# A change to a kernel

A Trainium2 kernel in Tile. Each change is traced through the code before it is run; then its result is given, and at the end why.

## The inputs

From the reference program:

~~~python
kernel_name = 'mk_prb_d1_jaxref_r8_0d6f52'
_drawn_inputs = setup_inputs
def setup_inputs(seed: int=0):
    np.random.seed(seed)
    _w = jnp.asarray
    def _L0_attn_setup():
        import jax, jax.numpy as jnp
        import numpy as np
        DIM_IN, DIM_K, DIM_V, N_QUERY = (128, 128, 128, 8)
        def _kaiming_uniform(key, shape):
            fan_in = shape[-2] if len(shape) > 1 else shape[-1]
            gain = 1.0 / np.sqrt(3.0)
            bound = gain * np.sqrt(3.0 / fan_in)
            return jax.random.uniform(key, shape, jnp.float32, -bound, bound)
        key = jax.random.key(seed)
        kx, kq, kk, kv, ko = jax.random.split(key, 5)
        x = jax.random.normal(kx, (4, 256, DIM_IN), dtype=jnp.float32)
        proj_q = _kaiming_uniform(kq, (N_QUERY, DIM_IN, DIM_K))
        proj_k = _kaiming_uniform(kk, (DIM_IN, DIM_K))
        proj_v = _kaiming_uniform(kv, (DIM_IN, DIM_V))
        proj_o = _kaiming_uniform(ko, (N_QUERY, DIM_IN, DIM_V))
        return {'x': x, 'proj_q': proj_q, 'proj_k': proj_k, 'proj_v': proj_v, 'proj_o': proj_o}
    _L0_attn_in = _L0_attn_setup()
    def _L0_ffn_setup():
        import jax, jax.numpy as jnp
        import numpy as np
        A, M, H = (4, 128, 128)
        E, N = (8, 512)
        key = jax.random.key(seed)
        kx, k1, k2 = jax.random.split(key, 3)
        x = jax.random.normal(kx, (A, M, H), dtype=jnp.float32)
        w1 = jax.random.normal(k1, (E, H, N), dtype=jnp.float32) * 0.02
        w2 = jax.random.normal(k2, (E, N, H), dtype=jnp.float32) * 0.02
        return {'x': x, 'w1': w1, 'w2': w2}
    _L0_ffn_in = _L0_ffn_setup()
    _d = {'L0_attn_x': _L0_attn_in['x'], 'L0_attn_proj_q': _L0_attn_in['proj_q'], 'L0_attn_proj_k': _L0_attn_in['proj_k'], 'L0_attn_proj_v': _L0_attn_in['proj_v'], 'L0_attn_proj_o': _L0_attn_in['proj_o'], 'L0_ffn_w1': _L0_ffn_in['w1'], 'L0_ffn_w2': _L0_ffn_in['w2']}
    _x0 = _d['L0_attn_x']
    _d['L0_attn_x'] = jax.random.normal(jax.random.fold_in(jax.random.key(seed), 1), (8, 1024, 128), dtype=_x0.dtype)
    del _x0
    return _d
def setup_inputs(seed=0):
    import zlib
    import numpy as np
    out = dict(_drawn_inputs(seed))
    spreads = {}
    factors = {}
    for name, (base, spread) in spreads.items():
        noise = np.random.default_rng([zlib.crc32(name.encode()), seed]).standard_normal(out[name].shape)
        drawn = base * np.exp(spread * noise) if base else spread * noise
        out[name] = jnp.asarray(drawn.astype(out[name].dtype))
    for name, factor in factors.items():
        out[name] = (out[name] * factor).astype(out[name].dtype)
    return out
~~~

## The kernel

This version passes the check below.

~~~python
from contextlib import ExitStack
import concourse.bass as bass
import concourse.tile as tile
from concourse import act_sets, mybir
from concourse.bass import ts
from concourse.masks import make_identity
from concourse._compat import with_exitstack
F32 = mybir.dt.float32
AF = mybir.ActivationFunctionType
ALU = mybir.AluOpType
AX = mybir.AxisListType
PSUM = bass.MemoryType.PSUM
@with_exitstack
def kernel_body(
    ctx: ExitStack,
    tc: tile.TileContext,
    x: bass.AP,
    proj_q: bass.AP,
    proj_k: bass.AP,
    proj_v: bass.AP,
    proj_o: bass.AP,
    w1: bass.AP,
    w2: bass.AP,
    out: bass.AP,
):
    nc = tc.nc
    ctx.enter_context(tc.manual_schedule())
    P = 128
    HP = P // 2
    EPS = 1e-5
    EXP_AND_LN = [s.name for s in act_sets.SETS].index("natural_log_exp_and_others")
    B, S, D = x.shape
    H = proj_q.shape[0]
    NE, _, NF = w1.shape
    NB = S // P
    GN = 4
    GS = GN * P
    NFC = NF // P
    Q = 32
    NQ = P // Q
    HC = NB // 2
    assert D == P and S == 2 * GS and NB == 2 * GN and NF == GS and H == 2 * GN
    assert NE * NFC == 32 and 2 <= B <= 8
    NS = B * H * NB
    LAG = 12
    const = ctx.enter_context(tc.tile_pool(name="const", bufs=1))
    batch = ctx.enter_context(tc.tile_pool(name="batch", bufs=2))
    late = ctx.enter_context(tc.tile_pool(name="late", bufs=1))
    rows = ctx.enter_context(tc.tile_pool(name="rows", bufs=3))
    work = ctx.enter_context(tc.tile_pool(name="work", bufs=2))
    small = ctx.enter_context(tc.tile_pool(name="small", bufs=4))
    ps_sc = ctx.enter_context(tc.tile_pool(name="ps_sc", bufs=2, space=PSUM))
    ps_acc = ctx.enter_context(tc.tile_pool(name="ps_acc", bufs=1, space=PSUM))
    def blocks(t):
        return t.rearrange("p (c d) -> p c d", d=P)
    def slot(name):
        return ps_sc.tile([P, S], F32, tag="sc", name=name)
    banks, pwf = [0], []
    def both_halves(dst, lhsT, rhs, start=True, stop=True):
        for half in range(2):
            r = ts(half, HP)
            nc.tensor.matmul(dst[r], lhsT=lhsT[:, r], rhs=rhs, start=start, stop=stop)
    def bank(name):
        banks[0] = (banks[0] + 1) % (3 if pwf else 4)
        return ps_acc.tile([P, GS], F32, tag=f"acc{banks[0]}", name=name)
    xs, xns, xnTs, qTs, vfs = {}, {}, {}, {}, {}
    def chunked(t):
        return t.rearrange("(c p) d -> p c d", p=P)
    def rows_tile(name):
        return rows.tile([P, NB, D], F32, tag="rows", name=name)
    def load_rows(b):
        xns[b] = rows_tile(f"xn_{b}")
        nc.sync.dma_start(xns[b], chunked(x[b]))
    def row_pieces(t, b, parts):
        if b == 0:
            per = t.rearrange("(r c q) d -> r q c d", r=NQ, q=Q)
            return [(ts(r, Q), slice(0, NB), per[r]) for r in range(NQ)]
        n = NB // parts
        order = range(parts) if b < B - 1 else reversed(range(parts))
        return [(slice(0, P), ts(k, n), chunked(t)[:, ts(i, n)]) for k, i in enumerate(order)]
    def load_x(b):
        xs[b] = late.tile([P, NB, D], F32, tag="x", name=f"x_{b}")
        for p, c, r in row_pieces(x[b], b, 1 if b < B - 1 else 2):
            nc.sync.dma_start(xs[b][p, c], r)
    def scratch(tag, size, pool=work, bufs=None):
        return pool.tile([P, size], F32, tag=tag, name=f"scratch_{tag}", bufs=bufs)
    TURNED = NQ * NB * Q * GN
    VF = GN * 7 * HC * HP
    s_q = scratch("turned", TURNED)
    wk, wq = s_q[:, :P], blocks(s_q[:, P : P + H * P])
    wkT = s_q[:, (H + 1) * P : (H + 2) * P]
    wqT = blocks(s_q[:, (H + 2) * P : (2 * H + 2) * P])
    wkqT = blocks(s_q[:, (H + 1) * P : (H + 3) * P])
    s_v = scratch("vf", VF, batch)
    wv, wo = s_v[:, :P], blocks(s_v[:, P : P + H * P])
    wvT = s_v[:, (H + 1) * P : (H + 2) * P]
    woT = blocks(s_v[:, (H + 2) * P : (2 * H + 2) * P])
    w1_turned = s_v[:, (2 * H + 2) * P : (2 * H + 2 + NE * NFC) * P]
    w1s = scratch("g0", TURNED)
    w2s = [blocks(scratch("f", TURNED // 2)) for _ in range(2)]
    nc.scalar.dma_start(wk, proj_k)
    nc.scalar.dma_start(wq[:, :1], proj_q[:1].rearrange("h d k -> d h k"))
    x_0 = late.tile([P, NB, D], F32, tag="x", name="x_0")
    for i in range(GN):
        nc.sync.dma_start(x_0[:, ts(i, 2)], chunked(x[0])[:, ts(i, 2)])
        if i == 1:
            nc.sync.dma_start(wq[:, 1:], proj_q[1:].rearrange("h d k -> d h k"))
    nc.sync.dma_start(wv, proj_v)
    nc.sync.dma_start(wo, proj_o.rearrange("h d v -> d h v"))
    nc.sync.dma_start(w1s.rearrange("p (e n) -> p e n", e=NE), w1.rearrange("e h n -> h e n"))
    for w, e in zip(w2s, (slice(0, NE // 2), slice(NE // 2, NE))):
        nc.sync.dma_start(
            w.rearrange("p (e c) h -> p e c h", c=NFC),
            w2[e].rearrange("e (c p) h -> p e c h", p=P),
        )
    idle = late.tile([P, GS], F32, tag="diff", name="idle")
    nc.gpsimd.memset(idle, 0.0)
    ident = const.tile([P, P], F32, tag="ident", name="ident")
    make_identity(nc, ident)
    eps = const.tile([P, 1], F32, tag="eps", name="eps")
    nc.gpsimd.memset(eps, EPS)
    warm = const.tile([P, 1], F32, tag="warm", name="warm")
    nc.scalar.add_instruction(
        mybir.InstLoadActFuncSet(
            name=nc.get_next_instruction_name(), act_func_set_id=EXP_AND_LN, ins=[], outs=[]
        )
    )
    nc.scalar.activation(warm, eps, AF.Exp)
    lo, hi = slice(0, HP), slice(HP, P)
    wqk = const.tile([P, H, P], F32, tag="wqk", name="wqk")
    wvo = const.tile([P, H, P], F32, tag="wvo", name="wvo")
    wf = const.tile([P, P], F32, tag="wf", name="wf")
    spread = const.tile([P, 3 * HP], F32, tag="spread", name="spread")
    moments = const.tile([P, B, NB, 2], F32, tag="moments", name="moments")
    rstd = const.tile([P, B, NB], F32, tag="rstd", name="rstd")
    def transposed(dst, srcs, name, copy):
        pt = blocks(bank(name))
        for c, src in enumerate(srcs):
            nc.tensor.transpose(pt[:, c, :], src, ident)
        copy(dst, pt[:, : len(srcs), :])
    def wqk_product(first, n):
        pt = blocks(bank(f"pwqk_{first}"))
        if first == 0:
            nc.tensor.matmul(pt[:, 0, :], lhsT=wqT[:, 0, :], rhs=wkT, start=True, stop=True)
        else:
            for c in range(n):
                both_halves(pt[:, c, :], wqT[:, first + c, :], wkT)
        nc.scalar.copy(wqk[:, first : first + n, :], pt[:, :n, :])
    def wvo_product(g):
        pt = bank(f"pwvo_{g}")
        both_halves(pt, wvT, woT[:, ts(g, GN), :])
        nc.scalar.copy(wvo[:, ts(g, GN), :], blocks(pt))
    wfT = s_v[:, :P]
    w1T = w1s.rearrange("p (j r i a) -> p j r i a", j=2, r=NQ, a=Q)
    def turn_w1(k):
        j, first = k // 2, k % 2 * NB
        src = w1s.rearrange("p (i k q) -> p i k q", k=NQ, q=Q)[:, ts(k, NB)]
        dst = w1_turned.rearrange("p (j k i a) -> p j i k a", j=2, k=NQ, a=Q)
        nc.vector.transpose(dst[:, j, first : first + NB], src)
    def move_w1(j):
        n = NE * NFC * Q // 2
        for r in range(NQ):
            for k in range(NQ):
                nc.sync.dma_start(
                    w1s[ts(k, Q), ts(j * NQ + r, n)], w1_turned[ts(r, Q), ts(j * NQ + k, n)]
                )
    def ffn_weights(k):
        if k == 0:
            pwf.append(ps_acc.tile([P, GS], F32, tag="acc3", name="pwf"))
        n = NE * NFC
        for i in range(8 * k, 8 * k + 8):
            w2_i = w2s[2 * i // n][:, i % (n // 2)]
            both_halves(pwf[0][:, :P], w2_i, w1T[:, 2 * i // n, :, i % (n // 2), :], i == 0, i == n - 1)
        if k == 3:
            nc.scalar.copy(wfT, pwf.pop()[:, :P])
    def row_stats(src, b, chunks):
        st = small.tile([P, len(chunks), 6], F32, tag="st", name=f"st_{b}_{chunks[0]}")
        for i, c in enumerate(chunks):
            nc.vector.bn_stats(st[:, i, :], src[:, c, :])
            nc.vector.bn_aggr(moments[:, b, c, :], st[:, i, :])
        rs = rstd[:, b, chunks[0] : chunks[-1] + 1]
        nc.scalar.activation(rs, moments[:, b, chunks[0] : chunks[-1] + 1, 1], AF.Ln, bias=eps)
        nc.scalar.activation(rs, rs, AF.Exp, scale=-0.5)
    def normalize(b, src, engine, chunks):
        for c in chunks:
            engine.tensor_scalar(
                xns[b][:, c, :],
                src[:, c, :],
                moments[:, b, c, 0:1],
                rstd[:, b, c : c + 1],
                ALU.subtract,
                ALU.mult,
            )
    turned_rows = {}
    def turn_rows(b):
        turned_rows[b] = rows_tile(f"xnt_{b}").rearrange("p a b -> p (a b)")
        nc.vector.transpose(
            turned_rows[b].rearrange("p (k c q) -> p c k q", k=NQ, q=Q),
            xns.pop(b).rearrange("p c (k q) -> p c k q", q=Q),
        )
    def move_rows(b, r):
        if r == 0:
            xnTs[b] = batch.tile([P, S], F32, tag="xnT", name=f"xnT_{b}")
        n = S // NQ
        for k in range(NQ):
            dst, src = xnTs[b][ts(k, Q)], turned_rows[b][ts(r, Q), ts(k, n)]
            if b < B - 1:
                nc.sync.dma_start(dst[:, ts(r, n)], src)
            else:
                dst = dst.rearrange("p (c r q) -> p r c q", r=NQ, q=Q)[:, r]
                nc.sync.dma_start(dst, src.rearrange("p (c q) -> p c q", q=Q))
        if r == NQ - 1:
            del turned_rows[b]
    def xn_t_pair(k, copy):
        if k == 0:
            xnTs[0] = batch.tile([P, S], F32, tag="xnT", name="xnT_0")
        pt = bank(f"pxn_0_{k}")
        for c in range(2):
            nc.tensor.transpose(pt[:, ts(c, P)], xns[0][:, 2 * k + c, :], ident)
        copy(xnTs[0][:, ts(k, 2 * P)], pt[:, : 2 * P])
    def queries(u, first=0, last=S, copy=nc.scalar.copy):
        b, h = divmod(u, H)
        if first == 0:
            qTs[u] = work.tile([P, S], F32, tag="qT", name=f"qT_{u}")
        n = last - first
        pq = slot(f"pq_{u}") if n == S else bank(f"pq_{u}_{first}")
        for c in range(0, n, GS):
            w = min(GS, n - c)
            both_halves(pq[:, c : c + w], wqk[:, h, :], xnTs[b][:, first + c : first + c + w])
        copy(qTs[u][:, first:last], pq[:, :n])
    def values(s, c):
        b, k = divmod(s, 2)
        if c == 0:
            vfs[s] = batch.tile([P, GN, 7, HC, HP], F32, tag="vf", name=f"vf_{s}")
        vf = vfs[s]
        if s == 0:
            pv = [bank(f"pv_{s}_{c}_{g}") for g in range(2)]
        else:
            both = slot(f"pv_{s}_{c}")
            pv = [both[:, ts(g, GS)] for g in range(2)]
        for g in range(2):
            both_halves(pv[g], xnTs[b][:, ts(c + g * HC, P)], wvo[:, ts(k, GN), :])
        v1, v2 = (t.rearrange("p (h j x) -> p h j x", h=GN, j=2) for t in pv)
        b11, b21, b22, t4, t1, t2, t3 = (vf[:, :, f, c] for f in range(7))
        b12 = t1
        nc.scalar.copy(vf[:, :, 0:5:4, c], v1)
        nc.scalar.copy(vf[:, :, 1:3, c], v2)
        nc.gpsimd.tensor_sub(t3, b22, b12)
        nc.gpsimd.tensor_sub(t1, b12, b11)
        nc.gpsimd.tensor_sub(t2, b22, t1)
        nc.gpsimd.tensor_sub(t4, b21, t2)
    sums, es, turned, g0s, g1s, f1s, f4s = {}, {}, {}, {}, {}, {}, {}
    pls = {}
    def logits_half(i, g):
        u, n = divmod(i, NB)
        if g == 0:
            pls[i] = slot(f"pl_{i}")
        both_halves(
            pls[i][:, ts(g, GS)], qTs[u][:, ts(n, P)], xnTs[u // H][:, ts(g, GS)]
        )
    def exponents(i):
        pl = pls.pop(i)
        nmax = small.tile([P, 1], F32, tag="nmax", name=f"nmax_{i}")
        nc.vector.reduce_max(nmax, pl, AX.X, negate=True)
        sums[i] = small.tile([P, 1], F32, tag="sums", name=f"sums_{i}")
        es[i] = work.tile([P, S], F32, tag="e", name=f"e_{i}")
        nc.scalar.activation(es[i], pl, AF.Exp, bias=nmax, accum_out=sums[i])
    def logits(i):
        logits_half(i, 0)
        logits_half(i, 1)
        exponents(i)
    def divide(i):
        rinv = small.tile([P, 1], F32, tag="rinv", name=f"rinv_{i}")
        nc.vector.reciprocal(rinv, sums.pop(i))
        nc.scalar.mul(es[i], es[i], rinv)
    def weights_t_pe(i):
        k, j = divmod(i, GN)
        u = k // 2
        if j == 0:
            g1s[u] = work.tile([P, NQ, NB, GN, Q], F32, tag="turned", name=f"g1_{u}")
        e = es.pop(i)
        pt = slot(f"pe_{i}")
        for c in range(NB):
            nc.tensor.transpose(pt[:, ts(c, P)], e[:, ts(c, P)], ident)
        for a, copy in enumerate((nc.scalar.copy, nc.vector.tensor_copy)):
            copy(
                g1s[u][:, :, ts(a, HC), j].rearrange("p r c q -> p c r q"),
                pt[:, ts(a, GS)].rearrange("p (c r q) -> p c r q", c=HC, q=Q),
            )
    def weights_t(i):
        k, j = divmod(i, GN)
        if j == 0:
            turned[k] = work.tile([P, NQ, NB, GN, Q], F32, tag="turned", name=f"turned_{k}")
        nc.vector.transpose(
            turned[k].rearrange("p k c t q -> p c k t q")[:, :, :, j, :],
            es.pop(i).rearrange("p (c k q) -> p c k q", k=NQ, q=Q),
        )
        if j == GN - 1:
            move_blocks(k)
    def move_blocks(k):
        src = turned.pop(k)
        u, g = divmod(k, 2)
        dst = work.tile(
            [P, NQ, NB, GN, Q], F32, tag=f"g{g}", name=f"g{g}_{u}", bufs=2 - g
        )
        (g1s if g else g0s)[u] = dst
        for r in range(NQ):
            for d in range(NQ):
                nc.sync.dma_start(dst[ts(d, Q), r], src[ts(r, Q), d])
    def key_half(t, a):
        return t[:, :, ts(a, HC)].rearrange("p r c t q -> p r c (t q)")
    def form(name, u):
        return work.tile([P, NQ, HC, GN * Q], F32, tag="f", name=f"{name}_{u}")
    def sum_early(u):
        if u < B * H - 1:
            f1s[u] = form("f1", u)
        else:
            f1s[u] = scratch("vf", VF, batch)[:, : TURNED // 2].rearrange(
                "p (r c x) -> p r c x", r=NQ, c=HC
            )
        nc.gpsimd.tensor_add(f1s[u], key_half(g0s[u], 0), key_half(g0s[u], 1))
    def sums_late(u, engine):
        x1, x2 = key_half(g0s[u], 0), key_half(g0s[u], 1)
        y1, y2 = key_half(g1s[u], 0), key_half(g1s[u], 1)
        engine.tensor_sub(x1, y1, x1)
        engine.tensor_sub(x2, f1s[u], y1)
        f4s[u] = form("f4", u)
        engine.tensor_sub(f4s[u], y2, x2)
    accs = {}
    def product(u, p, c):
        b, h = divmod(u, H)
        x1, x2 = key_half(g0s[u], 0), key_half(g0s[u], 1)
        y1, y2 = key_half(g1s[u], 0), key_half(g1s[u], 1)
        acc, half, f, w = {
            1: (0, 1, 0, y1),
            2: (0, 0, 1, y2),
            3: (2, 1, 2, f4s.get(u)),
            4: (3, c // 2, 3, x2),
            5: (1, 1, 4, f1s[u]),
            6: (2, 0, 5, x2),
            7: (1, 0, 6, x1),
        }[p]
        first, last = (0, HC - 1) if p != 4 else (2 * half, 2 * half + 1)
        if (b, acc) not in accs:
            accs[b, acc] = ps_acc.tile([P, GS], F32, tag=f"acc{acc}", name=f"acc{acc}_{b}")
        nc.tensor.matmul(
            accs[b, acc][ts(half, HP)],
            lhsT=vfs[u // GN][:, u % GN, f, c, :],
            rhs=w[:, :, c, :],
            start=(h == 0 and c == first),
            stop=(h == H - 1 and c == last),
        )
    def pair(u, j):
        if j < 2:
            product(u, 4, j)
            product(u, 4, j + 2)
        else:
            k, c = divmod(j - 2, HC)
            for p in ((2, 1), (7, 5), (6, 3))[k]:
                product(u, p, c)
    row_diffs, ends, ys, outs = {}, {}, {}, {}
    def row_diff(b):
        row_diffs[b] = late.tile([P, GS], F32, tag="diff", name=f"diff_{b}")
        nc.gpsimd.tensor_sub(row_diffs[b], xnTs[b][:, GS:], xnTs[b][:, :GS])
    def ffn(b, k):
        xn0, xn1 = xnTs[b][:, :GS], xnTs[b][:, GS:]
        terms = (
            ((0, lo, xn1), (1, hi, xn0)) if k == 0 else ((3, lo, xn0), (2, hi, row_diffs.pop(b)))
        )
        for acc, half, rows in terms:
            nc.tensor.matmul(
                accs[b, acc][half],
                lhsT=wf[:, half],
                rhs=rows.rearrange("d (t r q) -> d r t q", t=GN, q=Q),
                start=False,
                stop=False,
            )
    def in_order(t):
        return t.rearrange("p (r t q) -> p t r q", r=NQ, q=Q)
    def by_query(t):
        return t.rearrange("p (t r q) -> p t r q", t=GN, q=Q)
    def collect(b, n):
        if n == 0:
            tiles = [rows_tile(f"end{k}_{b}").rearrange("p a b -> p (a b)") for k in range(2)]
            ends[b] = [t[:, ts(k, GS)] for t in tiles for k in range(2)]
            ends[b].append(late.tile([P, GS], F32, tag="end", name=f"end_{b}"))
            ys[b] = tiles[1]
        p1, c1, y0, y1, c2 = (by_query(t) for t in ends[b])
        p4, p21, p75, p63 = ((b, k) for k in (3, 0, 1, 2))
        def top(k):
            return in_order(accs[k][lo])
        def bot(k):
            return in_order(accs[k][hi])
        add = nc.vector.tensor_add
        if n == 0:
            nc.scalar.copy(c1[lo], bot(p4))
        elif n == 1:
            add(c1[lo], top(p4), c1[lo])
            del accs[p4]
        elif n == 2:
            nc.scalar.copy(p1[hi], bot(p21))
            nc.scalar.copy(p1[lo], bot(p21))
        elif n == 3:
            add(c1[lo], bot(p21), c1[lo])
        elif n == 4:
            add(y1[lo], top(p21), p1[lo])
            del accs[p21]
        elif n == 5:
            add(c1[lo], top(p75), c1[lo])
        elif n == 6:
            add(c1[hi], bot(p75), p1[hi])
        elif n == 7:
            add(c2[hi], top(p75), c1[hi])
            del accs[p75]
        elif n == 8:
            add(y0[lo], top(p63), c1[lo])
        elif n == 9:
            add(y0[hi], top(p63), c2[hi])
        elif n == 10:
            add(y1[hi], bot(p63), c1[hi])
        elif n == 11:
            add(y1[hi], top(p63), y1[hi])
            del accs[p63]
    def turn_out(b):
        del ends[b]
        turned_rows[b] = rows_tile(f"yt_{b}").rearrange("p a b -> p (a b)")
        nc.vector.transpose(turned_rows[b], ys.pop(b))
    def move_out(b, r):
        if r == 0:
            outs[b] = rows_tile(f"out_{b}").rearrange("p a b -> p (a b)")
        n = S // NQ
        for k in range(NQ):
            nc.sync.dma_start(outs[b][ts(r, Q), ts(k, n)], turned_rows[b][ts(k, Q), ts(r, n)])
        if r == NQ - 1:
            del turned_rows[b]
    def finish(b):
        x_b = xs[b].rearrange("p c (k d) -> p c k d", k=NQ)
        y = outs.pop(b).rearrange("p (k c d) -> p c k d", k=NQ, d=Q)
        nc.gpsimd.tensor_add(x_b, y, x_b)
    def store(b):
        for p, c, r in row_pieces(out[b], b, 1):
            nc.sync.dma_start(r, xs[b][p, c])
        del xs[b]
    def ones_of_last_rows():
        nc.gpsimd.memset(spread, 0.0)
        for k in range(3):
            nc.gpsimd.tensor_copy(spread[lo, ts(k, HP)], ident[lo, lo])
        nc.gpsimd.tensor_copy(spread[hi, HP:P], ident[hi, hi])
    def last_rows(b, run):
        add = nc.vector.tensor_add
        tiles = [rows_tile(f"end{k}_{b}").rearrange("p a b -> p (a b)") for k in range(2)]
        p1, c1, y, x_ = (by_query(t[:, ts(k, GS)]) for t in tiles for k in range(2))
        p63 = rows_tile(f"end2_{b}").rearrange("p a b -> p (a b)")[:, :GS]
        def top(k):
            return in_order(accs[b, k][lo])
        def bot(k):
            return in_order(accs[b, k][hi])
        nc.scalar.copy(c1[lo], bot(3))
        sums_late(B * H - 1, nc.vector)
        add(c1[lo], top(3), c1[lo])
        run(len(jobs) - 8)
        nc.scalar.copy(p1[lo], bot(0))
        nc.scalar.copy(p1[hi], bot(0))
        add(x_[lo], top(0), p1[lo])
        add(c1[lo], p1[lo], c1[lo])
        run(4)
        add(y[lo], top(1), c1[lo])
        add(x_[hi], bot(1), p1[hi])
        add(y[hi], top(1), x_[hi])
        run(4)
        for k, copy in enumerate((nc.vector.tensor_copy, nc.scalar.copy)):
            t = slice(2 * k, 2 * k + 2)
            copy(by_query(p63)[:, t], in_order(accs[b, 2])[:, t])
        pos = [ps_sc.tile([P, S // GN], F32, tag="sc", name=f"po_{b}_{c}") for c in range(2)]
        for c, k in ((2, 3), (3, 0)):
            del accs[b, k]
            pos.append(ps_acc.tile([P, S // GN], F32, tag=f"acc{k}", name=f"po_{b}_{c}"))
        pos = [t.rearrange("p (k g d) -> p k g d", k=2, g=2) for t in pos]
        for c in range(GN):
            for g in range(2):
                first = (1 - g) * GS + c * P
                nc.tensor.matmul(
                    pos[c][:, :, g],
                    lhsT=tiles[1][:, first : first + P],
                    rhs=ident,
                    is_transpose=True,
                    start=(g == 0),
                    stop=False,
                )
        x_b = xs.pop(b).rearrange("p (g t) (k d) -> p t k g d", g=2, k=2)
        for c in range(GN):
            nc.tensor.matmul(
                pos[c].rearrange("p k g d -> p (k g d)")[:, HP:],
                lhsT=p63[:, ts(c, P)],
                rhs=spread,
                start=False,
                stop=True,
            )
            add(x_b[:, c], pos[c], x_b[:, c])
            if c % 2:
                for g, queue in enumerate((nc.sync, nc.scalar)):
                    rows_ = chunked(out[b])[:, (1 - g) * GN + c - 1 : (1 - g) * GN + c + 1]
                    src = x_b[:, c - 1 : c + 1, :, g].rearrange("p t k d -> p t (k d)")
                    queue.dma_start(rows_, src)
    def one(t):
        return t.rearrange("p (c x) -> p c x", c=1)
    pwqs = {}
    def turn_wq(first, last):
        pwqs[first] = blocks(bank(f"pwq_{first}"))
        for h in range(first, last):
            nc.tensor.transpose(pwqs[first][:, h - first, :], wq[:, h], ident)
    def copy_wq(first, last):
        nc.scalar.copy(wqT[:, first:last], pwqs.pop(first)[:, : last - first])
    def wo_part(g):
        heads = range(g * GN, (g + 1) * GN)
        transposed(woT[:, ts(g, GN)], [wo[:, h] for h in heads], f"pwo_{g}", nc.scalar.copy)
    CA, CB = range(GN), range(GN, NB)
    def keep_clock(*widths):
        for n in widths:
            nc.tensor.matmul(
                pidle[:, :n], lhsT=idle[:, :P], rhs=idle[:, :n], start=True, stop=True
            )
    def norm_pair(k):
        normalize(0, x_0, nc.vector, (2 * k, 2 * k + 1))
    def stats_pair(k):
        row_stats(x_0, 0, (2 * k, 2 * k + 1))
    pidle = slot("pidle")
    xns[0] = rows_tile("xn_0")
    keep_clock(GS)
    stats_pair(0)
    transposed(wkqT, [wk, wq[:, 0]], "pwk", nc.scalar.copy)
    keep_clock(P, P, P)
    stats_pair(1)
    wqk_product(0, 1)
    keep_clock(P, P)
    norm_pair(0)
    xn_t_pair(0, nc.scalar.copy)
    keep_clock(P)
    norm_pair(1)
    xn_t_pair(1, nc.scalar.copy)
    stats_pair(2)
    queries(0, 0, P)
    turn_wq(1, 4)
    stats_pair(3)
    logits_half(0, 0)
    copy_wq(1, 4)
    norm_pair(2)
    xn_t_pair(2, nc.scalar.copy)
    norm_pair(3)
    xn_t_pair(3, nc.vector.tensor_copy)
    turn_wq(4, 8)
    logits_half(0, 1)
    copy_wq(4, 8)
    wqk_product(1, 3)
    queries(0, P, GS)
    exponents(0)
    def turn_wf():
        pt = ps_acc.tile([P, P], F32, tag="acc2", name="pwf_t")
        nc.tensor.transpose(pt, wfT, ident)
        nc.scalar.copy(wf, pt)
    early = {
        0: [lambda: queries(0, GS, S)],
        1: [
            lambda: wqk_product(4, 4),
            lambda: queries(1, 0, GS),
            lambda: transposed(one(wvT), [wv], "pwv", nc.scalar.copy),
            lambda: wo_part(0),
        ],
        2: [lambda: queries(1, GS, S), lambda: wvo_product(0), lambda: wo_part(1)],
        3: [lambda: values(0, 0)],
        4: [lambda: values(0, 1)],
        5: [lambda: values(0, 2)],
        6: [lambda: values(0, 3)],
        7: [lambda: wvo_product(1)],
        8: [lambda: ffn_weights(0)],
        9: [lambda: ffn_weights(1)],
        10: [lambda: ffn_weights(2)],
        11: [lambda: ffn_weights(3)],
        13: [turn_wf],
    }
    PAIRS = (2, 2, 1, 2)
    COLLECT = {0: [0], 2: [1], 3: [2, 3], 4: [4], 6: [5], 7: [6, 7, 8], 8: [9], 10: [10], 11: [11]}
    FIRST_ROWS = 4
    ROWS = {
        0: lambda b: None if b == 1 else load_rows(b),
        4: lambda b: row_stats(xns[b], b, range(0, 3)),
        8: lambda b: row_stats(xns[b], b, range(3, 6)),
        12: lambda b: row_stats(xns[b], b, range(6, 8)),
        13: lambda b: normalize(b, xns[b], nc.gpsimd, CA),
        15: lambda b: normalize(b, xns[b], nc.gpsimd, CB),
    }
    jobs = []
    for u in range(B * H):
        jobs.extend((pair, u, j) for j in range(2 * (u == B * H - 1), 14))
        if u % H == H // 2:
            jobs.extend((ffn, u // H, k) for k in range(2))
    jobs.reverse()
    def run(n):
        for _ in range(n):
            job, *args = jobs.pop()
            job(*args)
    for i in range(NS):
        m = i % GN
        if i > 0:
            logits(i)
        for task in early.get(i, ()):
            task()
        if 0 <= i - 1 < NS - GN:
            weights_t(i - 1)
        divide(i)
        if i < 4:
            turn_w1(i)
        if i == 1:
            move_w1(0)
        if i == 3:
            load_rows(1)
            move_w1(1)
        v, n = divmod(i - LAG, NB)
        if n == 6 and v + 1 >= 0:
            sum_early(v + 1)
        if i >= LAG:
            run(PAIRS[m] + (n == 0 and v % H == H // 2 + 1) * 2)
            if n == 0:
                sums_late(v, nc.gpsimd)
        if NS - GN <= i - 1:
            weights_t_pe(i - 1)
        if i % NB == 0 and i > 0 and i // NB + 1 < B * H:
            queries(i // NB + 1)
        if i % NB == GN and i >= LAG:
            s, r = divmod(i + 20, 32)
            if s < 2 * B:
                values(s, r // NB)
        if i == 8:
            load_x(0)
        if i == NS // B:
            ones_of_last_rows()
        for b in range(1, B):
            r = i - FIRST_ROWS if b == 1 else i - (b - 2) * H * NB - 44
            if r in ROWS:
                ROWS[r](b)
            r = i - 20 if b == 1 else i - (b - 1) * H * NB
            if r in (0, 4, 8, 12):
                if r == 0:
                    turn_rows(b)
                move_rows(b, r // 4)
        b, r = divmod(i - 23, H * NB)
        if r == 0 and b < B:
            row_diff(b)
        b, r = divmod(i - 69, H * NB)
        if 0 <= b:
            for n in COLLECT.get(r, ()):
                collect(b, n)
            if r in (15, 19, 23, 27):
                if r == 15:
                    turn_out(b)
                move_out(b, (r - 15) // 4)
            elif r == 36:
                finish(b)
            elif r == 39:
                store(b)
            elif r == 43:
                load_x(b + 1)
    sum_early(B * H - 1)
    run(2)
    weights_t_pe(NS - 1)
    for j in range(2):
        pair(B * H - 1, j)
    last_rows(B - 1, run)
    assert not jobs and not ends and not xs and not es
_INS = [
    "L0_attn_x",
    "L0_attn_proj_q",
    "L0_attn_proj_k",
    "L0_attn_proj_v",
    "L0_attn_proj_o",
    "L0_ffn_w1",
    "L0_ffn_w2",
]
_OUTS = [((8, 1024, 128), "float32")]
def kernel(**inputs):
    import numpy as _np
    import concourse.bacc as _bacc
    import concourse.tile as _tile
    from concourse import mybir as _mybir
    from concourse.bass_utils import run_bass_kernel_spmd as _run
    nc = _bacc.Bacc("TRN2", target_bir_lowering=False, num_devices=1)
    arrays, args = {}, []
    for name in _INS:
        a = _np.ascontiguousarray(inputs[name])
        arrays[f"in_{name}_dram"] = a
        args.append(nc.dram_tensor(f"in_{name}_dram", a.shape, _mybir.dt.from_np(a.dtype), kind="ExternalInput").ap())
    for i, (shape, dtype) in enumerate(_OUTS):
        dt = _mybir.dt.from_np(_np.dtype(dtype))
        args.append(nc.dram_tensor(f"out_{i}_dram", shape, dt, kind="ExternalOutput").ap())
    with _tile.TileContext(nc) as tc:
        kernel_body(tc, *args)
    r = _run(nc, [arrays], core_ids=[0])
    got = tuple(r.results[0][f"out_{i}_dram"] for i in range(len(_OUTS)))
    return got[0]
~~~

## The check

Each version is built for the chip and then run in the instruction-level simulator with its race detector on. The run must end, and the outputs must be finite and agree with the reference within bounds. A version can fail by a data race, a semaphore race, a deadlock, NaN or inf, wrong values, a read of memory that it has not written, or a refusal by the build. The simulator fills memory that was never written with NaN and refuses most reads of bytes that still belong to an earlier tile. Tile gives a tile its slot at its first write; tiles of one tag take their slots in the order in which the code first writes them, while other ready work may be reordered; a deadlock over slots is found when the kernel is built.

## Change 1, to the kernel above

~~~diff
--- before.py
+++ after.py
@@ -49,6 +49,7 @@
     rows = ctx.enter_context(tc.tile_pool(name="rows", bufs=3))
     work = ctx.enter_context(tc.tile_pool(name="work", bufs=2))
     small = ctx.enter_context(tc.tile_pool(name="small", bufs=4))
+    dram = ctx.enter_context(tc.tile_pool(name="dram", bufs=1, space=bass.MemoryType.DRAM))
     ps_sc = ctx.enter_context(tc.tile_pool(name="ps_sc", bufs=2, space=PSUM))
     ps_acc = ctx.enter_context(tc.tile_pool(name="ps_acc", bufs=1, space=PSUM))
     def blocks(t):
@@ -61,7 +62,8 @@
             r = ts(half, HP)
             nc.tensor.matmul(dst[r], lhsT=lhsT[:, r], rhs=rhs, start=start, stop=stop)
     def bank(name):
-        banks[0] = (banks[0] + 1) % (3 if pwf else 4)
+        assert not pwf
+        banks[0] = (banks[0] + 1) % 4
         return ps_acc.tile([P, GS], F32, tag=f"acc{banks[0]}", name=name)
     xs, xns, xnTs, qTs, vfs = {}, {}, {}, {}, {}
     def chunked(t):
@@ -151,26 +153,27 @@
         both_halves(pt, wvT, woT[:, ts(g, GN), :])
         nc.scalar.copy(wvo[:, ts(g, GN), :], blocks(pt))
     wfT = s_v[:, :P]
-    w1T = w1s.rearrange("p (j r i a) -> p j r i a", j=2, r=NQ, a=Q)
+    w1T = w1s.rearrange("p (r i a) -> p r i a", r=NQ, a=Q)
+    w1_way = dram.tile([P, NQ, NE * NFC, Q], F32, tag="w1", name="w1_turned")
     def turn_w1(k):
-        j, first = k // 2, k % 2 * NB
-        src = w1s.rearrange("p (i k q) -> p i k q", k=NQ, q=Q)[:, ts(k, NB)]
-        dst = w1_turned.rearrange("p (j k i a) -> p j i k a", j=2, k=NQ, a=Q)
-        nc.vector.transpose(dst[:, j, first : first + NB], src)
-    def move_w1(j):
-        n = NE * NFC * Q // 2
-        for r in range(NQ):
-            for k in range(NQ):
-                nc.sync.dma_start(
-                    w1s[ts(k, Q), ts(j * NQ + r, n)], w1_turned[ts(r, Q), ts(j * NQ + k, n)]
-                )
+        i = ts(k, NB)
+        turned_i = w1_turned.rearrange("p (k i a) -> p k i a", k=NQ, a=Q)[:, :, i]
+        nc.vector.transpose(
+            turned_i.rearrange("p k i a -> p i k a"),
+            w1s.rearrange("p (i k q) -> p i k q", k=NQ, q=Q)[:, i],
+        )
+        nc.sync.dma_start(w1_way[:, :, i], turned_i)
+    def load_w1_turned():
+        for k in range(NQ):
+            src = w1_way.rearrange("(r q) k i a -> k q r (i a)", q=Q)[k]
+            nc.sync.dma_start(w1s[ts(k, Q)].rearrange("q (r n) -> q r n", r=NQ), src)
     def ffn_weights(k):
         if k == 0:
-            pwf.append(ps_acc.tile([P, GS], F32, tag="acc3", name="pwf"))
+            pwf.append(ps_acc.tile([P, GS], F32, tag="acc2", name="pwf"))
         n = NE * NFC
         for i in range(8 * k, 8 * k + 8):
             w2_i = w2s[2 * i // n][:, i % (n // 2)]
-            both_halves(pwf[0][:, :P], w2_i, w1T[:, 2 * i // n, :, i % (n // 2), :], i == 0, i == n - 1)
+            both_halves(pwf[0][:, :P], w2_i, w1T[:, :, i, :], i == 0, i == n - 1)
         if k == 3:
             nc.scalar.copy(wfT, pwf.pop()[:, :P])
     def row_stats(src, b, chunks):
@@ -250,7 +253,7 @@
         nc.gpsimd.tensor_sub(t2, b22, t1)
         nc.gpsimd.tensor_sub(t4, b21, t2)
     sums, es, turned, g0s, g1s, f1s, f4s = {}, {}, {}, {}, {}, {}, {}
-    pls = {}
+    pls, spare = {}, []
     def logits_half(i, g):
         u, n = divmod(i, NB)
         if g == 0:
@@ -263,7 +266,12 @@
         nmax = small.tile([P, 1], F32, tag="nmax", name=f"nmax_{i}")
         nc.vector.reduce_max(nmax, pl, AX.X, negate=True)
         sums[i] = small.tile([P, 1], F32, tag="sums", name=f"sums_{i}")
-        es[i] = work.tile([P, S], F32, tag="e", name=f"e_{i}")
+        if i == NS - GN:
+            spare.append(scratch("vf", VF, batch))
+        if i < NS - GN:
+            es[i] = work.tile([P, S], F32, tag="e", name=f"e_{i}")
+        else:
+            es[i] = spare[0][:, ts(i + GN - NS, S)]
         nc.scalar.activation(es[i], pl, AF.Exp, bias=nmax, accum_out=sums[i])
     def logits(i):
         logits_half(i, 0)
@@ -315,7 +323,7 @@
         if u < B * H - 1:
             f1s[u] = form("f1", u)
         else:
-            f1s[u] = scratch("vf", VF, batch)[:, : TURNED // 2].rearrange(
+            f1s[u] = spare[0][:, TURNED : TURNED + TURNED // 2].rearrange(
                 "p (r c x) -> p r c x", r=NQ, c=HC
             )
         nc.gpsimd.tensor_add(f1s[u], key_half(g0s[u], 0), key_half(g0s[u], 1))
@@ -572,13 +580,14 @@
         5: [lambda: values(0, 2)],
         6: [lambda: values(0, 3)],
         7: [lambda: wvo_product(1)],
-        8: [lambda: ffn_weights(0)],
-        9: [lambda: ffn_weights(1)],
-        10: [lambda: ffn_weights(2)],
-        11: [lambda: ffn_weights(3)],
-        13: [turn_wf],
+        9: [lambda: ffn_weights(0)],
+        10: [lambda: ffn_weights(1)],
+        11: [lambda: ffn_weights(2)],
+        12: [lambda: ffn_weights(3)],
+        14: [turn_wf],
     }
     PAIRS = (2, 2, 1, 2)
+    LAST_PAIRS = (2, 1, 1, 1)
     COLLECT = {0: [0], 2: [1], 3: [2, 3], 4: [4], 6: [5], 7: [6, 7, 8], 8: [9], 10: [10], 11: [11]}
     FIRST_ROWS = 4
     ROWS = {
@@ -610,20 +619,16 @@
         divide(i)
         if i < 4:
             turn_w1(i)
-        if i == 1:
-            move_w1(0)
         if i == 3:
             load_rows(1)
-            move_w1(1)
+            load_w1_turned()
         v, n = divmod(i - LAG, NB)
         if n == 6 and v + 1 >= 0:
             sum_early(v + 1)
         if i >= LAG:
-            run(PAIRS[m] + (n == 0 and v % H == H // 2 + 1) * 2)
+            run((PAIRS if i < NS - GN else LAST_PAIRS)[m] + (n == 0 and v % H == H // 2 + 1) * 2)
             if n == 0:
                 sums_late(v, nc.gpsimd)
-        if NS - GN <= i - 1:
-            weights_t_pe(i - 1)
         if i % NB == 0 and i > 0 and i // NB + 1 < B * H:
             queries(i // NB + 1)
         if i % NB == GN and i >= LAG:
@@ -661,7 +666,10 @@
             elif r == 43:
                 load_x(b + 1)
     sum_early(B * H - 1)
-    run(2)
+    weights_t_pe(NS - 4)
+    weights_t_pe(NS - 3)
+    run(3)
+    weights_t_pe(NS - 2)
     weights_t_pe(NS - 1)
     for j in range(2):
         pair(B * H - 1, j)
~~~

### Trace

1. The diff, hunk by hunk.
- New pool `dram`, DRAM space, one buffer.
- `bank` asserts `not pwf` and always rotates over four acc tags.
- `w1T` loses its `j` axis. `w1_way` is a DRAM tile [128, 4, 32, 32]. `turn_w1` transposes and then stores to DRAM. `load_w1_turned` replaces `move_w1`.
- `pwf` moves from tag acc3 to acc2.
- `es` of the last four rows and the last `f1` live in one `vf` scratch, `spare[0]`.
- `ffn_weights` moves from trips 8..11 to 9..12, `turn_wf` from 13 to 14.
- `LAST_PAIRS` applies to the last four trips. All four `weights_t_pe` calls now follow the loop, and `run(2)` becomes `run(3)` between them.

2. `bank` assert. `pwf` is non-empty from trip 9 to the end of `ffn_weights(3)` in trip 12. Does any `bank` call fall there? `queries(2)` in trip 8 and `queries(3)` in trip 16 have n == S and take `slot`. `values(1, 0)` in trip 12 has s = 1 and takes `slot`. `wvo_product(1)`, the last `bank` user, is in trip 7. The assert holds.

3. Turned w1, writing. For k = 0, i = 0..7: the input view is `p i k q` and the output `turned_i` is permuted to `p i k a`, both [128, 8, 4, 32]. VectorE transposes 32x32 blocks, so block (r; i, k) stays in partition group r. The old destination had the same block order, with i split by j. `w1_turned` holds 32·128 = 4096 columns = 4·32·32, so the view fits. Trips k = 1, 2, 3 cover i = 8..31. Each store covers `w1_way[:, :, i]` for its own i, so the four stores fill every element of the DRAM tile.

4. Turned w1, reading. `"(r q) k i a -> k q r (i a)"[k]` is [32, 4, 1024]. The destination `w1s[32k:32k+32]` as `q r n` is [32, 4, 1024]. Thus w1s[32k+q, r, i, a] = turned[32r+q, k, i, a] = w1[h = 32r+a, column 32k+q of chunk i]. The matmul's rhs `w1T[:, :, i, :]` gives columns (r, a) = h, as the old `w1T` did. Destination partitions come from dim 0 only; the step of whole rows is on the DRAM side, which the Trainium skill's DMA page permits.

5. Is the DRAM round trip ordered? The page says two DMAs on one queue are not ordered and that the completion semaphore is the order. `w1_way` is a pool tile, so Tile records its RAW dependence and generates that wait. The overwrite of `w1s` follows all four transposes, a WAR on the same tile. The stores end in trip 3, in the same trip as and before `load_w1_turned`. Every byte read has been written.

6. acc2 for `pwf`. Earlier acc2 tiles are evacuated by copies. `turn_wf` takes acc2 next in trip 14. The first product on acc2 is j = 10: cumulative jobs are 2, 4, 5, 7, 9, 11 after trips 12..17, so j = 10 comes in trip 17. Product 4 in trip 12 uses acc3, now free of `pwf`. The two halves of `pwf` lie in different quadrants, so each `start` clears only its own bits.

7. Slots behind the one-trip shift. `f1_0` (trip 10, `sum_early(0)`) takes w2s[0]'s slot; its last read, i = 15, is in `ffn_weights(1)`, trip 10, earlier in the trip. `f4_0` (trip 12) takes w2s[1]'s slot after `ffn_weights(3)`. `g0_1` takes `w1s`'s slot in trip 12 by `weights_t(11)`, after the tasks. These hold.

8. `vf` slots, with `turn_wf` at 14. `s_v` is the first `vf` tile, `vf_0` the second. `vf_1` is first written in trip 12 by ScalarE, in s_v's slot, and must follow the transpose of `wfT` in trip 14. Sc order is pl_11, pl_12, pv_1_0, pl_13, pl_14, so in code order pl_14 needs pv_1_0's slot, which is free only after the copies into `vf_1`. In code order TensorE reaches `logits(14)` before `turn_wf`. If each engine kept strict code order there would be a ring: pl_14, pv_1_0's copies, s_v's release, `turn_wf`, pl_14. Before the change `turn_wf` stood after pl_13, which needs only pl_12's slot, so no such ring arose.

9. Is that ring a real dependence? `turn_wf`'s transpose needs `wfT`, `ident` and acc2, all ready after trip 12; nothing in it reads pl_14 or shares its tag. The stated rule fixes only first writes within a tag and lets other ready work move. So the transpose can go ahead of the blocked `logits(14)`, release s_v and unblock the rest. `exponents(13)` likewise is ready on its own. What `tc.manual_schedule()` adds is not printed; if it pins each engine to code order, this place deadlocks at build. It stays as the main risk.

10. The tail buffer. VF = 4·7·4·64 = 7168 columns. `es` for 508..511 fill 0..4095; `f1` fills 4096..6143. The regions are disjoint and in bounds. The scratch replaces `vf_14`, used by u = 56..59, whose products end near trip 492; trip 508 is later. `sum_early(63)` is called only after the loop (v = 62, n = 6 would need trip 514), so `spare` exists.

11. Job counts. There are 63·14 + 12 + 16 = 910 jobs. Trips 12..511 run 125·7 + 16 − 2 = 889, and `run(3)` makes 892; 18 remain: six of u = 62 (j = 8..13) and twelve of u = 63. `last_rows` runs 10, 4, 4. The first ten end with j = 2..5 of u = 63, which close acc0 before `bot(0)` is copied; the next four close acc1, and the last four acc2. Each read follows its finished group.

12. `sums_late(63)` writes `f4_63` into f1_62's slot, still read by j = 8 and 9. Those matmuls need nothing later from VectorE, so the wait ends. Product 4 of u = 63 runs before x2 is overwritten.

13. `weights_t_pe(508)` allocates `g1_63` at j = 0; 509..511 fill it before `sums_late`. `es` is empty at the end. The two copies per call read different banks of `pt`.

14. Weighing: arithmetic, coverage and tail hold. The riskiest new access is `turn_wf` in trip 14 against `vf_1`; it closes only by moving ready work past `logits(14)`, which the stated rule allows. A pass is forecast, with a build-time deadlock the likely alternative.

Verdict before the run: it passes the check (chance of passing: 60 in 100).

### Result

The version deadlocked.

~~~text
DeadlockException: Deadlock detected!
Tile vf_1_659 (needed by I-665, InstTensorCopy from kernel.py::249) is waiting for a slot of tag 'vf' of pool 'batch' (bufs=2); all of that tag's slots are held by scratch_vf_84, vf_0_317.
Tile pl_14_700 (needed by I-701, InstMatmult from kernel.py::63) is waiting for a slot of tag 'sc' of pool 'ps_sc' (bufs=2); all of that tag's slots are held by pl_13_680, pv_1_0_660.
If the tiles on a line above must be live at the same time, raise bufs= for their tag or give some of them another tag.
  line 703, in kernel: with _tile.TileContext(nc) as tc:
~~~

## Trying a fix

Step 8 found this ring: I-665 is the copy into vf_1 waiting for scratch_vf_84, and I-701 is the matmul for pl_14 waiting for pv_1_0_660. The key `14: [turn_wf]` closes it. The last `wfT` read must precede `logits(14)`; trip 13 provides that.

~~~diff
--- before.py
+++ after.py
@@ -585,5 +585,5 @@
         11: [lambda: ffn_weights(2)],
         12: [lambda: ffn_weights(3)],
-        14: [turn_wf],
+        13: [turn_wf],
     }
     PAIRS = (2, 2, 1, 2)
~~~

The transpose now follows only `logits(13)`, whose slot comes from pl_12, released by `exponents(12)`. The `wfT` copy of `ffn_weights(3)` precedes the vf_1 copies on ScalarE in trip 12, and acc2 is free after it. So s_v is released and vf_1 can be written. No tile or byte is added. What remains is a fault hidden until now, in the DRAM round trip or the tail; both traced sound, so a pass is likely. Chance of passing: 88 in 100.

The patched version passed the check.

The run confirms the patch at trip 13; it was not run on a chip. The patch cures the ring and undoes one line of the change, giving up the trip between `ffn_weights(3)` and `turn_wf`. "The transpose now follows only `logits(13)`" is false: TensorE also has trip 12's products and the matmuls of `values(1, 0)` ahead.

## Why change 1 failed

The deciding rule is that one engine's instructions keep their code order here. That `tc.manual_schedule()` brings this is likely, since its body is not printed; the deadlock and the pass after moving one key both agree with it. A read that frees a slot must therefore not stand behind an instruction that waits for that slot, whether directly or, as here, through another tag and another engine. Before the change `turn_wf` ran in trip 13, behind `logits(13)`, whose slot needed nothing from `vf_1`.

On a chip. The build stops while the instructions are being ordered, so no program exists and nothing reaches a chip.

The trace in hindsight. Step 8 traced the exact ring; step 9 dismissed it: "So the transpose can go ahead of the blocked `logits(14)`, release s_v and unblock the rest." It assumed that ready work is moved past a blocked instruction on the same engine. Its next sentence, "`exponents(13)` likewise is ready on its own", fails in the same way: in code order the Exp of `exponents(13)` stands on ScalarE behind the blocked copies into `vf_1`. The kernel prints `ctx.enter_context(tc.manual_schedule())`, and the code places queue fillers by hand throughout (`PAIRS`, `early`, `keep_clock`), a sign that code order is meant to hold. Step 14 then ranked the deadlock as only an alternative.

Of the deciding steps, 2, 7 and 8 hold. The patched version keeps the DRAM round trip, the spare buffer and the new job counts, and it passes.

To carry over. When a task is moved to a later trip in a kernel under `tc.manual_schedule()`, list the tiles whose last use is in that task, and check that no instruction ahead of that use on its engine waits for one of their slots, directly or through other tags and engines.
